# Main-loop reschedule of the GNN edge pipeline: PSUM banks reassigned, node selection double-buffered and moved ahead, engine steps reordered

A Trainium2 kernel in raw Bass, reviewed for correctness before it was run.

## The reference

~~~python
import numpy as np
import jax
import jax.numpy as jnp
def _softmax(x, axis=-1):
    return jax.nn.softmax(x, axis=axis)
def _gelu(x):
    return jax.nn.gelu(x, approximate=True)
def _silu(x):
    return jax.nn.silu(x)
def _sigmoid(x):
    return jax.nn.sigmoid(x)
def _layernorm(x, axis=-1, eps=1e-05):
    m = jnp.mean(x, axis=axis, keepdims=True)
    v = jnp.var(x, axis=axis, keepdims=True)
    return (x - m) / jnp.sqrt(v + eps)
def _scatter_add(tgt, idx, src, axis=0):
    return tgt.at[idx].add(src)
def _segment_sum(src, seg, n):
    return jax.ops.segment_sum(src, seg, n)
kernel_name = 'mk_gnn_preln_d1_gnn_r8_89997f'
def setup_inputs(seed: int=0):
    np.random.seed(seed)
    _w = jnp.asarray
    def _rec_inputs():
        import jax
        import jax.numpy as jnp
        _gk = jax.random.key(seed)
        x = -0.0009044 + 1 * jax.random.normal(jax.random.fold_in(_gk, 1), (12500, 32), jnp.float32)
        _s = jax.random.randint(jax.random.fold_in(_gk, 2), (200000,), 0, 12500, jnp.int32)
        _d = jax.random.randint(jax.random.fold_in(_gk, 3), (200000,), 0, 12500, jnp.int32)
        _loop = jnp.arange(12500, dtype=jnp.int32)
        src = jnp.concatenate([_s, _d, _loop])
        dst = jnp.concatenate([_d, _s, _loop])
        _o = jnp.argsort(dst, stable=True)
        src = src[_o]
        dst = dst[_o]
        edge_attr_32 = 0.000196303 + 1.00016 * jax.random.normal(jax.random.fold_in(_gk, 11), (412500, 32), jnp.float32)
        return (x, src, dst, edge_attr_32)
    x, src, dst, edge_attr_32 = _rec_inputs()
    def _L0_gnn_setup():
        import jax, jax.numpy as jnp
        import numpy as np
        N_NODES = 6250
        N_EDGES = 100000
        X_DIM = 32
        E_DIM = 32
        HID = 64
        OUT = 32
        key = jax.random.key(seed)
        ks = jax.random.split(key, 6)
        x = jax.random.normal(ks[0], (N_NODES, X_DIM), dtype=jnp.float32)
        edge_index = jax.random.randint(ks[1], (2, N_EDGES), 0, N_NODES, dtype=jnp.int64)
        edge_attr = jax.random.normal(ks[2], (N_EDGES, E_DIM), dtype=jnp.float32)
        in_dim = 2 * X_DIM + E_DIM
        W1 = jax.random.normal(ks[3], (in_dim, HID), dtype=jnp.float32) * (1.0 / np.sqrt(in_dim))
        b1 = jnp.zeros((HID,), dtype=jnp.float32)
        W2 = jax.random.normal(ks[4], (HID, OUT), dtype=jnp.float32) * (1.0 / np.sqrt(HID))
        b2 = jnp.zeros((OUT,), dtype=jnp.float32)
        return {'x': x, 'edge_index': edge_index, 'edge_attr': edge_attr, 'W1': W1, 'b1': b1, 'W2': W2, 'b2': b2}
    _L0_gnn_all = _L0_gnn_setup()
    _L0_gnn_in = {k: v for k, v in _L0_gnn_all.items() if k in ('W1', 'b1', 'W2', 'b2')}
    del _L0_gnn_all
    return {'x': x, 'src': src, 'dst': dst, 'edge_attr_32': edge_attr_32, 'L0_gnn_W1': _L0_gnn_in['W1'], 'L0_gnn_b1': _L0_gnn_in['b1'], 'L0_gnn_W2': _L0_gnn_in['W2'], 'L0_gnn_b2': _L0_gnn_in['b2']}
def reference(x, src, dst, edge_attr_32, L0_gnn_W1, L0_gnn_b1, L0_gnn_W2, L0_gnn_b2):
    import jax
    import jax.numpy as jnp
    def _L0_gnn_ref(x, edge_index, edge_attr, W1, b1, W2, b2):
        import jax, jax.numpy as jnp
        import numpy as np
        N_NODES = 6250
        N_EDGES = 100000
        X_DIM = 32
        E_DIM = 32
        HID = 64
        OUT = 32
        num_nodes = x.shape[0]
        rol, col = (edge_index[0], edge_index[1])
        e_feat = jnp.concatenate([x[rol], x[col], edge_attr], axis=-1)
        h = jax.nn.relu(e_feat @ W1 + b1)
        v = h @ W2 + b2
        x_cand = jax.ops.segment_max(v, col, num_segments=num_nodes)
        return jnp.maximum(x_cand, x[:, -v.shape[-1]:])
    edge_index = jnp.stack([src, dst])
    h = jnp.maximum(_layernorm(x, axis=-1), 0.0)
    x = x + _L0_gnn_ref(h, edge_index, edge_attr_32, L0_gnn_W1, L0_gnn_b1, L0_gnn_W2, L0_gnn_b2)
    return x
_drawn_inputs = setup_inputs
def setup_inputs(seed=0):
    import zlib
    import numpy as np
    out = dict(_drawn_inputs(seed))
    spreads = {'L0_gnn_b1': (0.0, 0.1), 'L0_gnn_b2': (0.0, 0.1)}
    factors = {}
    for name, (base, spread) in spreads.items():
        noise = np.random.default_rng([zlib.crc32(name.encode()), seed]).standard_normal(out[name].shape)
        drawn = base * np.exp(spread * noise) if base else spread * noise
        out[name] = jnp.asarray(drawn.astype(out[name].dtype))
    for name, factor in factors.items():
        out[name] = (out[name] * factor).astype(out[name].dtype)
    return out
~~~

## The kernel before

This version passed the check below.

Parts that the change does not touch are left out, as marked.

~~~python
from contextlib import ExitStack
import concourse.bass as bass
from concourse import mybir
F32 = mybir.dt.float32
F32R = mybir.dt.float32r
BF16 = mybir.dt.bfloat16
I32 = mybir.dt.int32
U32 = mybir.dt.uint32
ALU = mybir.AluOpType
ACT = mybir.ActivationFunctionType
AX = mybir.AxisListType
P = 128
Q = 4
COLS = 8
CE = P * COLS
RING = 8
FOUR = RING // 2
UNROLL = 2 * RING
TWO = 2
UP = UNROLL // TWO
IDX = 4 * RING
PRE = 5
GK = COLS - 1
LEAD = 2
SA = 14
SG = 7
ROUND = 1.5 * 2 ** 23
WIN = 64
ANY = P * Q
OUT_PART = 28
EPS = 1e-5
def gnn_layer(nc, x, src, dst, edge_attr, W1, b1, W2, b2, src_cols, dst_first, attr_rows, sel_rows, sel_cols, out):
    N, D = x.shape
    E = src.shape[0]
    HID = W1.shape[1]
    C = -(-E // CE)
    LAST = E - CE
    T = -(-N // P)
    TAIL = N - (T - 1) * P
    TG = -(-T // Q)
    NB = -(-C // P)
    NP_ROWS = T * P + WIN
    assert D == 32 and HID == 64 and W2.shape[1] == D and C % TWO == 1
    FULLP = N // T
    REST = N - FULLP * T
    assert FULLP < P and T == SA * SG
    CPAD = sel_rows.shape[0]
    SN = SA * D
    h_dram = nc.dram_tensor("h_rows", (N, D), F32, kind="Internal").ap()
    term_dram = nc.dram_tensor("term_rows", (NP_ROWS + 1, 2 * HID), F32, kind="Internal").ap()
    term_blocks = bass.AP(term_dram.tensor, 0, [[HID, 2], [2 * HID, NP_ROWS], [1, 2 * HID]])
    loc_dram = nc.dram_tensor("loc_rows", (2, C, ANY), BF16, kind="Internal").ap()
    keep_dram = nc.dram_tensor("keep_rows", (Q, C, 2 * P), BF16, kind="Internal").ap()
    key_dram = nc.dram_tensor("key_rows", (CPAD, P), F32, kind="Internal").ap()
# ... lines 55 to 57 left out
    with ctx:
        def sb(name, shape, dt=F32):
            return ctx.enter_context(nc.sbuf_tensor(name, shape, dt))
        def pb(name, shape=(P, 4 * P)):
            return ctx.enter_context(nc.psum_tensor(name, list(shape), F32))
        def sem(name):
            return ctx.enter_context(nc.semaphore(name))
# ... lines 65 to 82 left out
        key_i = sb("key_i", [P, SG], I32)
        off_i = sb("off_i", [P, SA], I32)
        off_place = sb("off_place", [P, SA])
        edge_hot = sb("edge_hot", [P, 2, 4 * P])
        end_hot = sb("end_hot", [P, 2, COLS, WIN], F32R)
# ... lines 88 to 121 left out
        loc_stage = staged[1].bitcast(BF16).rearrange("p (m e) -> p m e", m=2)
        keep_stage = staged[2].bitcast(BF16).rearrange("p (m q n) -> p m q n", m=2, q=Q)
        end_stage = staged[3].bitcast(BF16).rearrange("p (m e) -> p m e", m=2)
        any_feat = feat[:, 0, :, :].rearrange("p (r z a) d -> p r z a d", r=2, z=2)
        is_end = [staged[0], hidden[:].rearrange("p c r n -> p (c r n)")]
        result = feat[:].rearrange("p r c k -> p (r c k)")[:, 0:Q * TG * D].rearrange("p (t d) -> p t d", d=D)
        shared = dst_rows[:].rearrange("p b e -> p (b e)")
        LOCS, KEEPS = RING * ANY // 2, RING * P
        loc_ring = shared[:, 0:LOCS].bitcast(BF16).rearrange("p (r e) -> p r e", e=ANY)
        keep_ring = shared[:, LOCS:LOCS + KEEPS].bitcast(BF16).rearrange("p (r n) -> p r n", n=2 * P)
        key_ring = shared[:, LOCS + KEEPS:LOCS + 2 * KEEPS].bitcast(F32).rearrange("p (r e) -> p r e", e=P)
        any_dst = loc_ring[0:1, 0:2, :].rearrange("p r e -> p (r e)").bitcast(I32)
        ps_feat = pb("ps_feat")
        ps_hid = pb("ps_hid", (P, 2, 4 * P))
        ps_val = pb("ps_val")
        ps_turned = pb("ps_turned")
        ps_picked = pb("ps_picked")
        ps_iota = pb("ps_iota")
        ps_spare = pb("ps_spare")
        ps_flag = ps_turned[:, 2 * P:3 * P]
        ps_sel = ps_spare[:, 0:SN]
        ps_made = [ps_val, ps_spare]
        end_bank = [ps_feat[:], ps_hid[:, 0, :], ps_turned[:], ps_picked[:]]
        ps_place = ps_iota[:, 0:WIN]
        iota_view = ps_place.unsqueeze(1).broadcast_to([P, TWO * COLS, WIN])
        key_place = ps_iota[:, WIN:WIN + SG]
        fin_bank = [ps_feat[:], ps_hid[:, 0, :], ps_val[:], ps_spare[:]]
        PIECES = [(0, FULLP // 16 * 16), (FULLP // 16 * 16, FULLP)]
        s_names = """const_ready root_ready blocks_ready w_in row_pad pads dst_in firsts_in x_win_in
            cent_done sq_done var_ready std_ready norm_step h_even_done h_stored
            base_step fall_done keep_staged end_staged half_ready end_turned end_kept loc_staged stage_pad zeros_ready term_stored
            chunk_begun followed feat_turned feat_t_ready edge_hot_ready hid_sum hid_ready val_sum val_ready
            best_half run_ready ends_turned ends_ready ends_split pick_ready best_done best_zero
            check_step worst_ready flag_turned flag_ready
            fin_turned fin_max fin_step out_ready out_done
            key_pad key_in key_step key_made key_out off_step table_ready hots_made sel_sum sel_step sel_ready
            any_in any_gather_begun any_turned any_t_ready any_hid_sum any_hid_ready
            any_val_sum any_val_ready any_begun any_zero any_done any_all_done"""
        S = {n: sem(n) for n in s_names.split()}
        s_gather = [sem(f"gathered{r}") for r in range(UNROLL)]
        s_idx = [sem(f"idx_in{n}") for n in range(IDX // RING)]
        s_keep = [sem(f"keep_in{n}") for n in range(2)]
# ... lines 164 to 172 left out
        SPLIT = NP_ROWS - 3 * T * D // 2
        halves = [(0, T // 2), (T // 2, T)]
        NPART = FULLP + 1
# ... lines 176 to 178 left out
        PER_HALF = [16 * (sum(z > a for a, z in PIECES) + (REST > t0)) for t0, _ in halves]
        EVEN = sum(PER_HALF)
        attr = edge_attr.rearrange("e f -> (e f)")
        AW = 4 * P
        NBD = 4 + 2 + 2 + 2 * Q
        AUX = 16 * (2 + FOUR)
        NP, NG = -(-C // TWO), -(-C // FOUR)
        LOOPS = (NP - PRE) // UP
        TURN = 16 * GK
        def known(s):
            return isinstance(s, int)
        def later(i, n):
            return not known(i) or n > 0
        def steps(eng, step, after={}):
            for v in range(PRE):
# ... lines 194 to 196 left out
            with eng.Fori(0, LOOPS) as i:
                for u in range(UP):
                    step(i, PRE + u)
            for v in range(PRE + UP * LOOPS, NP):
                step(0, v)
        def wide(i, v):
            return min(TWO, C - TWO * v) if known(i) else TWO
        def is_chunk(i, c):
            return not known(i) or c < C
        def load_rows(eng, s, half, count):
# ... lines 207 to 238 left out
        def node_terms(eng, copy, par):
            groups = list(range(par, TG, 2))
            def take_turned(n):
                eng.wait_ge(s_ht_turned[par], n + 1)
                if n >= 2:
                    eng.wait_ge(s_term_made[par], n - 1)
                copy(turned_h[par][:, n % 2, :], ps_made[par][:, 0:P]).then_inc(s_ht_out[par], 1)
            take_turned(0)
            for n, g in enumerate(groups):
# ... lines 248 to 256 left out
        def _(sp):
# ... lines 258 to 333 left out
            sp.wait_ge(S["term_stored"], 16 * (1 + len(h_parts)))
            sp.wait_ge(S["check_step"], 2)
            sp.wait_ge(S["end_turned"], NB)
            sp.wait_ge(S["key_out"], 16 * -(-CPAD // P))
            for n in range(2):
                load_key(FOUR * n, n)
            for n in range(2):
                load_rows(sp, FOUR * n, n, FOUR)
                load_terms(FOUR * n, n, FOUR)
                load_keep(FOUR * n, n, FOUR)
            sp.wait_ge(S["hots_made"], 2)
            load_key(2 * FOUR, 0)
            def group(i, g):
                if is_chunk(i, FOUR * g + 3 * FOUR):
                    sp.wait_ge(S["hots_made"], i * UNROLL + 2 * g + 4)
                    load_key(i * (UNROLL * 2) + FOUR * g + 3 * FOUR, (g + 1) % 2)
                sp.wait_ge(S["hid_sum"], i * UNROLL + 2 * g + 2)
                if g % 2 == 0 and is_chunk(i, FOUR * g + 3 * RING):
                    load_idx(i * (UNROLL * 2 * COLS) + (FOUR * g + 3 * RING) * COLS, (g // 2 + 3) % 4)
                count = min(FOUR, C - FOUR * (g + 2)) if known(i) else FOUR
                load_terms(i * (UNROLL * 2) + FOUR * g + 2 * FOUR, g % 2, count)
                sp.wait_ge(S["run_ready"], i * UNROLL + 2 * g + 2)
                load_keep(i * (UNROLL * 2) + FOUR * g + 2 * FOUR, g % 2, count)
            with sp.Fori(0, (NG - 2) // 8) as i:
# ... lines 358 to 381 left out
        def _(pool):
            nc.gpsimd.memset(ident[:], 0.0).then_inc(S["const_ready"], 1)
            pool.wait_ge(S["const_ready"], 1)
            nc.gpsimd.affine_select(out=ident[:], in_=ident[:], compare_op=ALU.not_equal, fill=1.0, base=0,
                                    pattern=[[-1, P]], channel_multiplier=1).then_inc(S["const_ready"], 1)
            nc.gpsimd.iota(iota_i[:], pattern=[[1, WIN]], base=1, channel_multiplier=0).then_inc(S["const_ready"], 1)
            nc.gpsimd.iota(place_i[:], pattern=[[0, 1]], base=0, channel_multiplier=1).then_inc(S["const_ready"], 1)
            nc.gpsimd.iota(key_i[:], pattern=[[1, SG]], base=0, channel_multiplier=SG).then_inc(S["const_ready"], 1)
            nc.gpsimd.iota(off_i[:], pattern=[[1, SA]], base=0, channel_multiplier=0).then_inc(S["const_ready"], 1)
            pool.wait_ge(S["blocks_ready"], 2)
            for a in range(2):
                for z, row in enumerate((0, 2 * D)):
                    k = 2 * D * z + D * a
                    pool.dma_start(w1_blk[k:k + D, HID * a:HID * a + HID], W1[row:row + D, :]).then_inc(S["w_in"], 16)
                pool.dma_start(w2_blk[HID * a:HID * a + HID, D * a:D * a + D], W2).then_inc(S["w_in"], 16)
                pool.dma_start(b1_col[HID * a:HID * a + HID, :], b1.rearrange("(p a) -> p a", a=1)).then_inc(S["w_in"], 16)
            pool.wait_ge(S["pads"], 1)
            for t in range(Q):
                pool.dma_start(w1_dst[D * t:D * t + D, t, :], W1[D:2 * D, :]).then_inc(S["w_in"], 16)
                pool.dma_start(b2_col[D * t:D * t + D, :], b2.rearrange("(p a) -> p a", a=1)).then_inc(S["w_in"], 16)
            pool.wait_ge(S["h_stored"], EVEN)
            def follow(i, v, n):
                if n == 0 and (not known(i) or v >= 2):
                    pool.wait_ge(S["run_ready"], i * UNROLL + v - 1)
                elif n == 3:
                    pool.wait_ge(S["edge_hot_ready"], i * UNROLL + v + 1)
                elif n == 6:
                    pool.wait_ge(S["sel_ready"], i * IDX + TWO * v + 3)
                elif n == 9:
                    pool.wait_ge(S["hots_made"], i * UNROLL + v + 3)
                elif n == 11:
                    pool.wait_ge(S["sel_ready"], i * IDX + TWO * v + 4)
                else:
                    return
                pool.sem_inc(S["followed"], 1)
            def step(i, c):
                slot = c % UNROLL
                if c % RING == 0:
                    pool.wait_ge(s_idx[c // RING % 4], i * 16 + (c // IDX * 16 + 16))
                if c % TWO == 0 and (not known(i) or c >= UNROLL):
                    pool.wait_ge(S["feat_turned"], i * UNROLL + ((c - UNROLL) // TWO + 1))
                pool.sem_inc(S["chunk_begun"], 1)
                for k in range(GK):
                    if c >= TWO * LEAD or not known(i):
                        follow(i, c // TWO - LEAD, c % TWO * GK + k)
                    nc.gpsimd.indirect_dma_start(
                        feat[:, slot, k, :], None, h_dram,
                        bass.IndirectOffsetOnAxis(ap=idx[:, c % IDX, k:k + 1].bitcast(U32), axis=0),
                    ).then_inc(s_gather[slot], 16)
            begin = UNROLL + (C - UNROLL) % IDX
            for c in range(begin):
                step(0, c)
            with pool.Fori(0, (C - begin) // IDX) as i:
                for u in range(IDX):
                    step(i, begin + u)
            pool.wait_ge(S["flag_ready"], 1)
            with pool.If(pool.value_load(flag[0:1, 0:1], min_val=0, max_val=1)):
                def any_step(c, at):
                    pool.wait_ge(S["any_in"], c * 80 + 80)
                    pool.sem_inc(S["any_gather_begun"], 1)
                    for q in range(Q):
                        for n, to in enumerate((any_feat[:, q // 2, 0, q % 2, :], any_dst_h[:, D * q:D * q + D])):
# ... lines 444 to 446 left out
                            ).then_inc(s_any_gather[q], 16)
                any_steps(pool, any_step)
            pool.wait_ge(S["x_win_in"], 32)
            for i, (a, z) in enumerate(out_parts):
                pool.wait_ge(S["fin_step"], i + 1)
                if z == T:
                    nc.gpsimd.tensor_add(result[0:TAIL, T - 1, :], result[0:TAIL, T - 1, :], x_even[0:TAIL, T - 1, :])
# ... lines 454 to 457 left out
        def _(pe):
            pe.wait_ge(S["const_ready"], 2)
            pe.wait_ge(S["w_in"], 16 * NBD)
            def turn_h(g):
# ... lines 462 to 464 left out
                if g >= 2:
                    pe.wait_ge(s_ht_out[g % 2], g // 2)
                pe.transpose(ps_made[g % 2][:, 0:P], h_win[:, Q * g:Q * g + Q, :].rearrange("p t d -> p (t d)"),
                             ident[:]).then_inc(s_ht_turned[g % 2], 1)
            def turn_features(i, v):
                n = wide(i, v)
                pe.wait_ge(S["sel_ready"], i * UNROLL + TWO * v + n)
                for c in range(TWO * v, TWO * v + n):
                    slot = c % UNROLL
                    pe.wait_ge(s_gather[slot], i * TURN + (c // UNROLL * TURN + TURN))
                    for b in range(2):
                        to = 2 * P * (c % TWO) + P * b
                        mm = pe.transpose(ps_feat[:, to:to + P],
                                          feat[:, slot, Q * b:Q * b + Q, :].rearrange("p q d -> p (q d)"), ident[:])
                mm.then_inc(S["feat_turned"], 1)
            for g in range(2):
                turn_h(g)
            pe.wait_ge(S["half_ready"], 1)
            for b in range(NB):
# ... lines 484 to 487 left out
                for k in range(COLS):
                    mm = pe.matmul(end_bank[b % 2 * 2 + k // Q][:, P * (k % Q):P * (k % Q) + r],
                                   end_stage[0:r, b % 2, :].rearrange("r (p k) -> r k p", k=COLS)[:, k, :],
                                   ident_half[0:r, 0:r], start=True, stop=True)
                mm.then_inc(S["end_turned"], 1)
            for g in range(TG):
                pe.wait_ge(s_ht_out[g % 2], g // 2 + 1)
                if g >= 2:
                    pe.wait_ge(s_term_out[g % 2], g // 2)
                pe.matmul(ps_made[g % 2][:, 2 * P:4 * P], turned_h[g % 2][:, g // 2 % 2, :],
                          w1_dst[:].rearrange("p t k -> p (t k)"), start=True, stop=True
                          ).then_inc(s_term_made[g % 2], 1)
                if g + 2 < TG:
                    turn_h(g + 2)
            def select(i, c):
                pe.wait_ge(S["hots_made"], i * UP + c // TWO + 1)
                if not known(i) or c > 0:
                    pe.wait_ge(S["sel_step"], i * UNROLL + c)
                for g in range(SG):
                    for half in range(2):
                        mm = pe.matmul(ps_sel, key_hot[:, c // TWO % 2, g, P * (c % TWO):P * (c % TWO) + P],
                                       table[half][:, g, :], start=(g == 0 and half == 0),
                                       stop=(g == SG - 1 and half == 1))
                mm.then_inc(S["sel_sum"], 1)
            def first_layer(i, v):
                pe.wait_ge(S["edge_hot_ready"], i * UP + v + 1)
                pe.wait_ge(S["feat_t_ready"], i * UP + v + 1)
                for c in range(wide(i, v)):
                    slot = (TWO * v + c) % RING
                    pe.matmul(ps_hid[:, c, :], w1_blk[:], feat_t[:, slot, :], start=True, stop=False,
                              skip_group_check=True)
                    mm = pe.matmul(ps_hid[:, c, :], term_ring[:, slot, :], edge_hot[:, c, :],
                                   start=False, stop=True, skip_group_check=True)
                mm.then_inc(S["hid_sum"], 1)
            def second_layer(i, v):
                n = wide(i, v)
                pe.wait_ge(S["hid_ready"], i * UP + v + 1)
                for r in range(2):
                    mm = pe.matmul(ps_val[HID * r:HID * r + HID, 0:n * 2 * P], w2_blk[:], hidden[:, 0:n, r, :],
                                   start=True, stop=True, skip_group_check=True)
                mm.then_inc(S["val_sum"], 1)
            def turn_ends(i, v):
                if not later(i, v):
                    pe.wait_ge(S["check_step"], 7)
                pe.wait_ge(S["run_ready"], i * UP + v + 1)
                for c in range(wide(i, v)):
                    for b in range(2):
                        to = 2 * P * c + P * b
                        mm = pe.transpose(ps_turned[:, to:to + P], running[:, c, b, :], ident[:])
                mm.then_inc(S["ends_turned"], 1)
            def pick_ends(i, v):
                pe.wait_ge(S["ends_split"], i * UP + v + 1)
                for c in range(wide(i, v)):
                    for b in range(2):
                        for half in range(2):
                            mm = pe.matmul(ps_picked[:, Q * WIN * c:Q * WIN * c + Q * WIN], ends[half][:, c, b, :],
                                           end_hot[:, c, Q * b:Q * b + Q, :].rearrange("p q n -> p (q n)"),
                                           start=(b == 0 and half == 0), stop=(b == 1 and half == 1))
                mm.then_inc(S["pick_ready"], 1)
            def step(i, v):
                if later(i, v):
                    first_layer(i, v - 1)
                if later(i, v - 1):
                    turn_ends(i, v - 2)
                turn_features(i, v)
                if is_chunk(i, TWO * v + 2):
                    select(i, TWO * v + 2)
                if later(i, v):
                    second_layer(i, v - 1)
                if later(i, v - 1):
                    pick_ends(i, v - 2)
                if is_chunk(i, TWO * v + 3):
                    select(i, TWO * v + 3)
            def turn_worst():
                pe.wait_ge(S["worst_ready"], 1)
                pe.transpose(ps_flag[0:1, :], worst[:], ident[:]).then_inc(S["flag_turned"], 1)
            for par in range(2):
                pe.wait_ge(s_term_out[par], (TG + 1 - par) // 2)
            pe.wait_ge(S["table_ready"], 2)
            for c in range(TWO):
                select(0, c)
            steps(pe, step, {1: turn_worst})
            first_layer(0, NP - 1)
            turn_ends(0, NP - 2)
            second_layer(0, NP - 1)
            pick_ends(0, NP - 2)
            turn_ends(0, NP - 1)
            pick_ends(0, NP - 1)
            pe.wait_ge(S["flag_ready"], 1)
            with pe.If(pe.value_load(flag[0:1, 0:1], min_val=0, max_val=1)):
                def any_step(c, at):
                    for q in range(Q):
                        pe.wait_ge(s_any_gather[q], c * 32 + 32)
                    for k in range(2):
                        pe.transpose(ps_feat[:, P * k:P * k + P],
                                     any_feat[:, k, :, :, :].rearrange("p z a d -> p (z a d)"), ident[:])
                    pe.transpose(ps_turned[:, 0:P], any_dst_h[:], ident[:]).then_inc(S["any_turned"], 1)
                    pe.wait_ge(S["any_t_ready"], c * 2 + 2)
                    for k in range(2):
                        pe.matmul(ps_hid[:, 0, P * k:P * k + P], w1_blk[:], feat_t[:, 0, P * k:P * k + P],
                                  start=True, stop=False, skip_group_check=True)
                        mm = pe.matmul(ps_hid[:, 0, P * k:P * k + P],
                                       w1_dst[:, 2 * k:2 * k + 2, :].rearrange("p t k -> p (t k)"), running[:, 0, 0, :],
                                       start=False, stop=True, skip_group_check=True)
                    mm.then_inc(S["any_hid_sum"], 1)
                    pe.wait_ge(S["any_hid_ready"], c + 1)
                    for k in range(2):
                        mm = pe.matmul(ps_val[HID * k:HID * k + HID, 0:P], w2_blk[:],
                                       hidden[:, 0, 0, P * k:P * k + P], start=True, stop=True, skip_group_check=True)
                    mm.then_inc(S["any_val_sum"], 1)
                any_steps(pe, any_step)
                pe.wait_ge(S["any_all_done"], 1)
            pe.wait_ge(S["best_done"], 1)
            for g in range(TG):
                if g >= len(fin_bank):
                    pe.wait_ge(S["fin_max"], g - len(fin_bank) + 1)
                bank = fin_bank[g % len(fin_bank)]
                for t in range(Q * g, min(Q * g + Q, T)):
                    mm = pe.transpose(bank[:, P * (t % Q):P * (t % Q) + P], best[:, P * t:P * t + P], ident[:])
                mm.then_inc(S["fin_turned"], 1)
        @block.scalar
        def _(act):
# ... lines 610 to 617 left out
            nc.scalar.copy(table[0][:].rearrange("p g (f a) -> p g a f", f=D),
                           h_even.rearrange("p (g a) f -> p g a f", a=SA)).then_inc(S["table_ready"], 1)
            act.wait_ge(S["base_step"], 3)
            for b in range(NB):
# ... lines 622 to 624 left out
                for half in range(2):
                    mm = nc.scalar.activation(
                        loc_stage[0:r, b % 2, :].rearrange("r (a c b p) -> r b p c a", a=2, b=2, c=2)[:, half, :, :, :],
                        dst_rows[0:r, b, ANY * half:ANY * half + ANY].rearrange("r (p c a) -> r p c a", c=2, a=2),
                        ACT.Identity, bias=base[0:r, 1, b:b + 1])
                mm.then_inc(S["loc_staged"], 1)
            for b in range(NB):
                r = rows_of(b)
# ... lines 633 to 655 left out
            def take_features(i, v):
                n, slot = wide(i, v), TWO * v % RING
                act.wait_ge(S["feat_turned"], i * UP + v + 1)
                for r in range(2):
                    mm = nc.scalar.copy(feat_t[0:2 * D, slot:slot + n, 2 * P * r:2 * P * r + 2 * P],
                                        ps_feat[2 * D * r:2 * D * r + 2 * D, 0:2 * P * n]
                                        .rearrange("p (c e) -> p c e", c=n))
                mm.then_inc(S["feat_t_ready"], 1)
            def add_bias(i, v):
                n = wide(i, v)
# ... lines 666 to 686 left out
            with act.If(act.value_load(flag[0:1, 0:1], min_val=0, max_val=1)):
                def any_step(c, at):
                    act.wait_ge(S["any_turned"], c + 1)
                    nc.scalar.copy(feat_t[:, 0, 0:2 * P], ps_feat[:, 0:2 * P]).then_inc(S["any_t_ready"], 1)
                    nc.scalar.copy(running[:, 0, 0, :], ps_turned[:, 0:P]).then_inc(S["any_t_ready"], 1)
                    act.wait_ge(S["any_hid_sum"], c + 1)
                    nc.scalar.activation(hidden[:, 0, 0, :], ps_hid[:, 0, 0:2 * P],
# ... lines 694 to 699 left out
        def _(dve):
# ... lines 701 to 767 left out
            for b in range(NB):
# ... lines 769 to 796 left out
                for half in range(2):
                    lo = ANY * half
                    mm = nc.vector.scalar_tensor_tensor(
# ... lines 800 to 802 left out
                        op0=ALU.subtract, op1=ALU.mult)
                mm.then_inc(S["end_staged"], 1)
            nc.vector.tensor_reduce(places[:, 0, :], dst_rows[:, :, 0:Q], AX.X, ALU.min).then_inc(S["check_step"], 1)
            nc.vector.tensor_reduce(places[:, 1, :], dst_rows[:, :, CE - Q:CE], AX.X,
                                    ALU.max).then_inc(S["check_step"], 1)
            dve.wait_ge(S["check_step"], 2)
            nc.vector.tensor_tensor(places[:, 0, :], base[:, 0, :], places[:, 0, :],
                                    ALU.subtract).then_inc(S["check_step"], 1)
            nc.vector.tensor_tensor(places[:, 1, :], places[:, 1, :], base[:, 0, :],
                                    ALU.subtract).then_inc(S["check_step"], 1)
            dve.wait_ge(S["check_step"], 4)
            nc.vector.tensor_scalar(places[:, 1, :], places[:, 1, :], WIN - 1.0, None,
                                    ALU.subtract).then_inc(S["check_step"], 1)
            dve.wait_ge(S["check_step"], 5)
            nc.vector.tensor_reduce(wrong[:, NB:NB + 2], places[:], AX.X, ALU.max).then_inc(S["check_step"], 1)
            dve.wait_ge(S["check_step"], 6)
            nc.vector.tensor_reduce(worst[:], wrong[:], AX.X, ALU.max).then_inc(S["worst_ready"], 1)
            dve.wait_ge(S["const_ready"], 6)
# ... lines 821 to 827 left out
            def scan(i, v):
# ... lines 829 to 832 left out
                nc.vector.tensor_tensor_scan(running[:, 0:n, :, :].rearrange("p c b n -> p (c b n)"),
                                             keep_ring[:, slot:slot + n, :].rearrange("p c n -> p (c n)"),
                                             ps_val[:, 0:2 * P * n], 0.0, ALU.mult, ALU.max).then_inc(S["run_ready"], 1)
            def place_edges(i, v):
                n, slot = wide(i, v), TWO * v % RING
                if v % 2 == 0:
                    dve.wait_ge(s_aux[v // 2 % 2], i * (2 * AUX) + (v // 4 * AUX + AUX))
                if later(i, v):
                    dve.wait_ge(S["hid_sum"], i * UP + v)
                nc.vector.tensor_scalar(edge_hot[:, 0:n, :], loc_ring[:, slot:slot + n, :], place[:, 0:1], None,
                                        ALU.is_equal).then_inc(S["edge_hot_ready"], 1)
            def place_keys(i, v):
                slot = TWO * v % RING
                if v % 2 == 0:
                    dve.wait_ge(s_key[v // 2 % 2], i * 32 + (v // 4 * 16 + 16))
                nc.vector.tensor_tensor(
                    key_hot[:, v % 2, :, :],
                    key_ring[:, slot:slot + TWO, :].rearrange("p c e -> p (c e)").unsqueeze(1)
                    .broadcast_to([P, SG, TWO * P]),
                    key_place.unsqueeze(2).broadcast_to([P, SG, TWO * P]),
                    ALU.is_equal).then_inc(S["hots_made"], 1)
            def take_selected(i, c):
                if known(i) and c % TWO:
                    dve.wait_ge(S["sel_ready"], c)
                dve.wait_ge(S["sel_sum"], i * UNROLL + c + 1)
                nc.vector.scalar_tensor_tensor(
                    out=sel_tmp[:].rearrange("p (f a) -> p f a", a=SA),
                    in0=off_place[:].unsqueeze(1).broadcast_to([P, D, SA]),
                    scalar=offset[:, bass.ds(i * UNROLL + c, 1)],
                    in1=ps_sel.rearrange("p (f a) -> p f a", a=SA),
                    op0=ALU.is_equal, op1=ALU.mult).then_inc(S["sel_step"], 1)
                dve.wait_ge(S["sel_step"], i * UNROLL + c + 1)
                nc.vector.tensor_reduce(feat[:, c % UNROLL, GK, :], sel_tmp[:].rearrange("p (f a) -> p f a", a=SA),
                                        AX.X, ALU.add).then_inc(S["sel_ready"], 1)
            def place_ends(i, v):
                n, c = wide(i, v), TWO * v
                nc.vector.tensor_tensor(
                    end_hot[:, 0:n, :, :].rearrange("p c k n -> p (c k) n"), iota_view[:, 0:n * COLS, :],
                    (end_all[:, c:c + n, :] if known(i) else end_all[:, bass.ds(i * UNROLL + c, n), :])
                    .rearrange("p c k -> p (c k)").unsqueeze(2).broadcast_to([P, n * COLS, WIN]), ALU.is_equal)
            def split_ends(i, v):
                n = wide(i, v)
                dve.wait_ge(S["ends_ready"], i * UP + v + 1)
                flat = [ends[half][:, 0:n, :, :].rearrange("p c b n -> p (c b n)") for half in range(2)]
                nc.vector.tensor_tensor(flat[1], ps_turned[:, 0:2 * P * n], flat[0].bitcast(F32), ALU.subtract
                                        ).then_inc(S["ends_split"], 1)
            def keep_best(i, v):
                n = wide(i, v)
                dve.wait_ge(S["pick_ready"], i * UP + v + 1)
                if not later(i, v):
                    dve.wait_ge(S["best_zero"], 1)
                for c in range(n):
                    at = dve.value_load(firsts[0:1, bass.ds(i * UNROLL + TWO * v + c, 1)], min_val=0, max_val=N - 1)
                    if c > 0:
                        dve.wait_ge(S["best_half"], i * UP + v + 1)
                    for q in range(Q):
                        col = best[D * q:D * q + D, bass.ds(at, WIN)]
                        to = Q * WIN * c + WIN * q
                        mm = nc.vector.tensor_tensor(col, ps_picked[D * q:D * q + D, to:to + WIN], col, ALU.max)
                    if c == 0 and n > 1:
                        mm.then_inc(S["best_half"], 1)
                if known(i) and v == NP - 1:
                    mm.then_inc(S["best_done"], 1)
            def step(i, v):
                if later(i, v - 1):
                    scan(i, v - 2)
                    place_ends(i, v - 2)
                    split_ends(i, v - 2)
                place_edges(i, v)
                if is_chunk(i, TWO * v + 2):
                    take_selected(i, TWO * v + 2)
                if is_chunk(i, TWO * v + 4):
                    place_keys(i, v + 2)
                if later(i, v - 1):
                    keep_best(i, v - 2)
                if is_chunk(i, TWO * v + 3):
                    take_selected(i, TWO * v + 3)
                if known(i) and v == 1:
                    dve.wait_ge(S["term_stored"], 16 * (1 + len(h_parts)))
                    nc.vector.memset(term_stage, 0.0).then_inc(S["best_zero"], 1)
            def check():
                dve.wait_ge(S["flag_turned"], 1)
                nc.vector.tensor_reduce(flag_f[:], ps_flag[0:1, :], AX.X, ALU.max).then_inc(S["check_step"], 1)
                dve.wait_ge(S["check_step"], 7)
                nc.vector.tensor_scalar(flag[:], flag_f[:], 0.0, None, ALU.is_gt).then_inc(S["flag_ready"], 1)
            dve.wait_ge(S["const_ready"], 7)
            dve.wait_ge(S["off_step"], 5)
            dve.wait_ge(S["end_kept"], 2 * NB)
            dve.wait_ge(S["firsts_in"], 16)
            for v in range(2):
                place_keys(0, v)
            for c in range(TWO):
                take_selected(0, c)
            steps(dve, step, {1: check})
            scan(0, NP - 2)
            place_ends(0, NP - 2)
            split_ends(0, NP - 2)
            keep_best(0, NP - 2)
            scan(0, NP - 1)
            place_ends(0, NP - 1)
            split_ends(0, NP - 1)
            keep_best(0, NP - 1)
            dve.wait_ge(S["best_done"], 1)
            dve.wait_ge(S["flag_ready"], 1)
            with dve.If(dve.value_load(flag[0:1, 0:1], min_val=0, max_val=1)):
                nc.vector.memset(best[:], 0.0).then_inc(S["any_zero"], 1)
                dve.wait_ge(S["any_zero"], 1)
                dve.sem_inc(S["any_done"], 1)
                def any_step(c, at_):
# ... lines 942 to 953 left out
            for i, (a, z) in enumerate(out_parts):
                for g in range(a // Q, -(-z // Q)):
                    t1 = min(Q * g + Q, T)
                    dve.wait_ge(S["fin_turned"], g + 1)
                    bank = fin_bank[g % len(fin_bank)]
                    nc.vector.tensor_reduce(result[:, Q * g:t1, :],
                                            bank.rearrange("p (t q d) -> p t d q", q=Q, d=D)[:, 0:t1 - Q * g, :, :],
                                            AX.X, ALU.max).then_inc(S["fin_max"], 1)
                dve.wait_ge(S["fin_max"], -(-z // Q))
                nc.vector.tensor_tensor(result[:, a:z, :], result[:, a:z, :], h_win[:, a:z, :],
                                        ALU.max).then_inc(S["fin_step"], 1)
_OUT = "out_dram"
def kernel(x, src, dst, edge_attr_32, L0_gnn_W1, L0_gnn_b1, L0_gnn_W2, L0_gnn_b2):
# ... lines 967 to 984 left out
    for name, a in given.items():
        a = np.ascontiguousarray(a)
        arrays[name + "_in"] = a
        aps[name] = nc.dram_tensor(name + "_in", a.shape, mybir.dt.from_np(a.dtype), kind="ExternalInput").ap()
    aps["out"] = nc.dram_tensor(_OUT, arrays["x_in"].shape, F32, kind="ExternalOutput").ap()
# ... lines 990 to 993 left out
~~~

## The change

The change gives the selection matmuls two PSUM banks, so that TensorE can compute the source rows of later chunks while VectorE still reduces earlier ones. The second bank is gained by letting the transposed run ends share `ps_val` with the second layer's output and by moving the flag row into `ps_picked`. Selections run two pairs ahead and key one-hots three pairs ahead. The first layer of a pair moves into that pair's own step, and VectorE and the GpSimd pacing follow the new order.

~~~diff
--- before.py
+++ after.py
@@ -133,20 +133,20 @@
         any_dst = loc_ring[0:1, 0:2, :].rearrange("p r e -> p (r e)").bitcast(I32)
         ps_feat = pb("ps_feat")
         ps_hid = pb("ps_hid", (P, 2, 4 * P))
         ps_val = pb("ps_val")
-        ps_turned = pb("ps_turned")
         ps_picked = pb("ps_picked")
         ps_iota = pb("ps_iota")
-        ps_spare = pb("ps_spare")
-        ps_flag = ps_turned[:, 2 * P:3 * P]
-        ps_sel = ps_spare[:, 0:SN]
-        ps_made = [ps_val, ps_spare]
-        end_bank = [ps_feat[:], ps_hid[:, 0, :], ps_turned[:], ps_picked[:]]
+        ps_spare = [pb(f"ps_spare{n}") for n in range(2)]
+        ps_turned = ps_val
+        ps_flag = ps_picked[:, 2 * P:3 * P]
+        ps_sel = [bank[:, 0:SN] for bank in ps_spare]
+        ps_made = [ps_val, ps_spare[0]]
+        end_bank = [ps_feat[:], ps_hid[:, 0, :], ps_hid[:, 1, :], ps_picked[:]]
         ps_place = ps_iota[:, 0:WIN]
         iota_view = ps_place.unsqueeze(1).broadcast_to([P, TWO * COLS, WIN])
         key_place = ps_iota[:, WIN:WIN + SG]
-        fin_bank = [ps_feat[:], ps_hid[:, 0, :], ps_val[:], ps_spare[:]]
+        fin_bank = [ps_feat[:], ps_hid[:, 0, :], ps_val[:], ps_spare[0][:]]
         PIECES = [(0, FULLP // 16 * 16), (FULLP // 16 * 16, FULLP)]
         s_names = """const_ready root_ready blocks_ready w_in row_pad pads dst_in firsts_in x_win_in
             cent_done sq_done var_ready std_ready norm_step h_even_done h_stored
             base_step fall_done keep_staged end_staged half_ready end_turned end_kept loc_staged stage_pad zeros_ready term_stored
@@ -407,11 +407,11 @@
                     pool.wait_ge(S["edge_hot_ready"], i * UNROLL + v + 1)
                 elif n == 6:
                     pool.wait_ge(S["sel_ready"], i * IDX + TWO * v + 3)
                 elif n == 9:
-                    pool.wait_ge(S["hots_made"], i * UNROLL + v + 3)
-                elif n == 11:
                     pool.wait_ge(S["sel_ready"], i * IDX + TWO * v + 4)
+                elif n == 11 and (not known(i) or v >= 2):
+                    pool.wait_ge(S["best_half"], i * UNROLL + v - 1)
                 else:
                     return
                 pool.sem_inc(S["followed"], 1)
             def step(i, c):
@@ -500,13 +500,13 @@
                 if g + 2 < TG:
                     turn_h(g + 2)
             def select(i, c):
                 pe.wait_ge(S["hots_made"], i * UP + c // TWO + 1)
-                if not known(i) or c > 0:
-                    pe.wait_ge(S["sel_step"], i * UNROLL + c)
+                if not known(i) or c >= TWO:
+                    pe.wait_ge(S["sel_step"], i * UNROLL + c - 1)
                 for g in range(SG):
                     for half in range(2):
-                        mm = pe.matmul(ps_sel, key_hot[:, c // TWO % 2, g, P * (c % TWO):P * (c % TWO) + P],
+                        mm = pe.matmul(ps_sel[c % TWO], key_hot[:, c // TWO % 2, g, P * (c % TWO):P * (c % TWO) + P],
                                        table[half][:, g, :], start=(g == 0 and half == 0),
                                        stop=(g == SG - 1 and half == 1))
                 mm.then_inc(S["sel_sum"], 1)
             def first_layer(i, v):
@@ -526,17 +526,17 @@
                     mm = pe.matmul(ps_val[HID * r:HID * r + HID, 0:n * 2 * P], w2_blk[:], hidden[:, 0:n, r, :],
                                    start=True, stop=True, skip_group_check=True)
                 mm.then_inc(S["val_sum"], 1)
             def turn_ends(i, v):
-                if not later(i, v):
-                    pe.wait_ge(S["check_step"], 7)
                 pe.wait_ge(S["run_ready"], i * UP + v + 1)
                 for c in range(wide(i, v)):
                     for b in range(2):
                         to = 2 * P * c + P * b
                         mm = pe.transpose(ps_turned[:, to:to + P], running[:, c, b, :], ident[:])
                 mm.then_inc(S["ends_turned"], 1)
             def pick_ends(i, v):
+                if not later(i, v):
+                    pe.wait_ge(S["check_step"], 7)
                 pe.wait_ge(S["ends_split"], i * UP + v + 1)
                 for c in range(wide(i, v)):
                     for b in range(2):
                         for half in range(2):
@@ -544,34 +544,31 @@
                                            end_hot[:, c, Q * b:Q * b + Q, :].rearrange("p q n -> p (q n)"),
                                            start=(b == 0 and half == 0), stop=(b == 1 and half == 1))
                 mm.then_inc(S["pick_ready"], 1)
             def step(i, v):
-                if later(i, v):
-                    first_layer(i, v - 1)
                 if later(i, v - 1):
                     turn_ends(i, v - 2)
                 turn_features(i, v)
-                if is_chunk(i, TWO * v + 2):
-                    select(i, TWO * v + 2)
+                if later(i, v - 1):
+                    pick_ends(i, v - 2)
                 if later(i, v):
                     second_layer(i, v - 1)
-                if later(i, v - 1):
-                    pick_ends(i, v - 2)
-                if is_chunk(i, TWO * v + 3):
-                    select(i, TWO * v + 3)
+                first_layer(i, v)
+                for c in range(TWO * v + 2 * TWO, TWO * v + 3 * TWO):
+                    if is_chunk(i, c):
+                        select(i, c)
             def turn_worst():
                 pe.wait_ge(S["worst_ready"], 1)
                 pe.transpose(ps_flag[0:1, :], worst[:], ident[:]).then_inc(S["flag_turned"], 1)
             for par in range(2):
                 pe.wait_ge(s_term_out[par], (TG + 1 - par) // 2)
             pe.wait_ge(S["table_ready"], 2)
-            for c in range(TWO):
+            for c in range(2 * TWO):
                 select(0, c)
             steps(pe, step, {1: turn_worst})
-            first_layer(0, NP - 1)
             turn_ends(0, NP - 2)
+            pick_ends(0, NP - 2)
             second_layer(0, NP - 1)
-            pick_ends(0, NP - 2)
             turn_ends(0, NP - 1)
             pick_ends(0, NP - 1)
             pe.wait_ge(S["flag_ready"], 1)
             with pe.If(pe.value_load(flag[0:1, 0:1], min_val=0, max_val=1)):
@@ -851,16 +848,16 @@
                     .broadcast_to([P, SG, TWO * P]),
                     key_place.unsqueeze(2).broadcast_to([P, SG, TWO * P]),
                     ALU.is_equal).then_inc(S["hots_made"], 1)
             def take_selected(i, c):
-                if known(i) and c % TWO:
-                    dve.wait_ge(S["sel_ready"], c)
+                if c % TWO:
+                    dve.wait_ge(S["sel_ready"], i * UNROLL + c)
                 dve.wait_ge(S["sel_sum"], i * UNROLL + c + 1)
                 nc.vector.scalar_tensor_tensor(
                     out=sel_tmp[:].rearrange("p (f a) -> p f a", a=SA),
                     in0=off_place[:].unsqueeze(1).broadcast_to([P, D, SA]),
                     scalar=offset[:, bass.ds(i * UNROLL + c, 1)],
-                    in1=ps_sel.rearrange("p (f a) -> p f a", a=SA),
+                    in1=ps_sel[c % TWO].rearrange("p (f a) -> p f a", a=SA),
                     op0=ALU.is_equal, op1=ALU.mult).then_inc(S["sel_step"], 1)
                 dve.wait_ge(S["sel_step"], i * UNROLL + c + 1)
                 nc.vector.tensor_reduce(feat[:, c % UNROLL, GK, :], sel_tmp[:].rearrange("p (f a) -> p f a", a=SA),
                                         AX.X, ALU.add).then_inc(S["sel_ready"], 1)
@@ -896,18 +893,19 @@
             def step(i, v):
                 if later(i, v - 1):
                     scan(i, v - 2)
                     place_ends(i, v - 2)
-                    split_ends(i, v - 2)
                 place_edges(i, v)
                 if is_chunk(i, TWO * v + 2):
                     take_selected(i, TWO * v + 2)
-                if is_chunk(i, TWO * v + 4):
-                    place_keys(i, v + 2)
+                if later(i, v - 1):
+                    split_ends(i, v - 2)
+                if is_chunk(i, TWO * v + 3):
+                    take_selected(i, TWO * v + 3)
+                if is_chunk(i, TWO * v + 6):
+                    place_keys(i, v + 3)
                 if later(i, v - 1):
                     keep_best(i, v - 2)
-                if is_chunk(i, TWO * v + 3):
-                    take_selected(i, TWO * v + 3)
                 if known(i) and v == 1:
                     dve.wait_ge(S["term_stored"], 16 * (1 + len(h_parts)))
                     nc.vector.memset(term_stage, 0.0).then_inc(S["best_zero"], 1)
             def check():
@@ -922,8 +920,9 @@
             for v in range(2):
                 place_keys(0, v)
             for c in range(TWO):
                 take_selected(0, c)
+            place_keys(0, 2)
             steps(dve, step, {1: check})
             scan(0, NP - 2)
             place_ends(0, NP - 2)
             split_ends(0, NP - 2)
~~~

## The check

The check is the build for the chip, then a run in the instruction-level simulator with its race detector on. The run must end, and the outputs must be finite and agree with the reference within bounds. The ways it can end:

A. it passes
B. a data race: two accesses to the same memory (SBUF, PSUM or DRAM) that nothing orders, a PSUM bank conflict among them
C. a semaphore race: a wait that different increments can meet, or an increment or clear that is not ordered with a wait and can change what the wait sees
D. deadlock or hang: instructions wait on each other for ever, whether the build finds the cycle, the simulator stops, or the run times out
E. NaN or inf turns up in an output or on the way
F. wrong values: finite, but they differ from the reference by more than the check allows
G. a read of memory that was never written or still holds another tile's data, or an access out of bounds
H. the build refuses the kernel: no space, an operand or instruction that the hardware rules do not allow, or a check of the builder such as low-precision accumulation
I. the chip stops the program with an error

## The review, before the run

**PSUM budget.** Feat 1, hid 2, val 1, picked 1, iota 1 and spare 2 make eight banks. It fits.

**`ps_val` shared with `ps_turned`.**
- `turn_ends(v-2)` waits `run_ready >= v-1`, so `scan(v-2)` has finished reading.
- `second_layer(v-1)` follows `pick_ends(v-2)`, which waits `ends_split`. `split_ends` itself waits `ends_ready`, so both readers are done. Safe, including the new tail order.

**`ps_flag` in `ps_picked`.** `turn_worst` writes it after step 1, and `pick_ends(0)` waits `check_step >= 7`, the reduce that reads it. VectorE reaches `check` without needing `pick_ends(0)`. Safe.

**`end_bank[2]` in `ps_hid`.** `first_layer(0)` waits `edge_hot_ready`, and VectorE makes that only after `end_kept >= 2*NB`. Safe.

**`ps_sel` pair.** `select(c)` waits `sel_step >= c-1`, so the read of chunk c-2 in the same bank is complete. Chunks 0 and 1 need no wait. Safe.

**`key_hot`.** `place_keys(v+3)` overwrites pair v+1 after `take_selected(2v+3)` saw `sel_sum >= 2v+4`. PE wants `hots_made >= v+3` for pair v+2, made in VectorE step v-1. SP's key load for group g needs only pair 2g-3 placed. No cycle.

**`ps_hid`, `hidden`, `ps_feat`, `edge_hot`.** `first_layer(v)` follows `second_layer(v-1)`, which waited `hid_ready >= v`. `hidden` is rewritten only after `hid_sum` of v, issued behind that read. `ps_feat` is rewritten after `feat_t_ready >= v`. `place_edges(v)` waits `hid_sum >= v`. Safe.

**`running`, `ends`, `end_hot`, `best`.** The chain of `val_sum`, `ends_turned`, `ends_split` and `pick_ready` still orders each reuse.

**GpSimd pacing.** `best_half >= v-1` needs `keep_best(v-2)`, while the pool is at pair v+2. That needs gathers only through pair v. The last pair has width 1 and no `best_half` increment, but the largest such wait is v=198. No hang. No visible code waits on `followed`, whose count changes.

**`sel_tmp`, the least trusted place.** There is one buffer. `take_selected(c)` writes it with `scalar_tensor_tensor`, and a `tensor_reduce` then reads it and increments `sel_ready`. The next write needs `sel_ready >= c`. Odd chunks now wait explicitly: `if c % TWO: dve.wait_ge(S["sel_ready"], i * UNROLL + c)`.

Even chunks used to be covered through PE. `select(2v+2)` came after `turn_features(v)`, which waits `sel_ready >= 2v+2`, so `sel_sum` carried the ordering. Now `select(2v+2)` runs in PE step v-1, or in the prologue. It knows only `sel_ready >= 2v` or less, and its `sel_step` wait covers chunk 2v.

In steady state VectorE's own `best_half` wait in `keep_best` lies between an odd chunk and the next even one, and that covers the reduce. `keep_best` first runs in step 2, so the first trips need separate counting:
- c=2: `place_keys(0, 2)` and `place_edges(0)` follow reduce(1). They wait on `s_key` and `s_aux`, which are DMA loads independent of it. `sel_sum >= 3` comes from `select(2)`, which needs `hots_made >= 2` and `sel_step >= 1`. Nothing proves `sel_ready >= 2`.
- c=4: `place_keys(3)` has no wait, and `place_edges(1)` waits `hid_sum >= 1`, from a PE step that saw `sel_ready >= 2`. `select(4)` needs `sel_step >= 3`. Nothing proves `sel_ready >= 4`.
- c=6: `check()` waits its own `check_step >= 7` in between, so it is covered.

So the writes for chunks 2 and 4 overwrite `sel_tmp` with no semaphore behind the previous read. Both accesses are on VectorE, so the values probably survive. The existing odd-chunk wait guards exactly this write-after-read, which suggests the detector counts it. If the detector accepts engine order for a read followed by a write, the version passes.

**Numerics, shapes, dtypes.** The arithmetic is unchanged. Both selection banks use the same `SN` = 448 columns, which fit in one bank.

A 34%, B 55%, C 2%, D 4%, E 0.5%, F 2%, G 1%, H 1%, I 0.5%.

Forecast: B.

## The result

The version failed with a data race.

~~~text
RaceCondition: Single-core race (core 0)
WRITE(sel_tmp) without proper synchronization with prior op READ(sel_tmp) which is DVE instruction #108, but this WRITE is only synchronized with DVE instructions through #107.
Prior Instruction I-5000 : DVE TensorReduce wait:S[sel_step]>=2 out=[dt.float32@feat_set+480:[[4096, 128], [1, 32]]] in=[dt.float32@sel_tmp_set:[[448, 128], [14, 32], [1, 14]]] op=AluOpType.add axis=AxisListType.X  update:S[sel_ready]++1
Current Instruction I-5006 : DVE TensorScalarPtr wait:S[sel_sum]>=3 out=[dt.float32@sel_tmp_set:[[448, 128], [1, 448]]] in=[dt.float32@off_place_set:[[14, 128], [0, 32], [1, 14]], dt.float32@offset_set+2:[[408, 128], [1, 1]], dt.float32@ps_spare0_set:[[512, 128], [1, 448]]] op0=AluOpType.is_equal reverse0=False op1=AluOpType.mult reverse1=False apply_transpose=False is_tensor_scalar_addr=False is_scalar_tensor_tensor=True is_tensor_tensor_scan=False negate_second_output=False  update:S[sel_step]++1
~~~

## The repair

A later version passed the same check. Against the failing version:

~~~diff
--- before.py
+++ after.py
@@ -843,19 +843,19 @@
                 if v % 2 == 0:
                     dve.wait_ge(s_key[v // 2 % 2], i * 32 + (v // 4 * 16 + 16))
                 nc.vector.tensor_tensor(
                     key_hot[:, v % 2, :, :],
                     key_ring[:, slot:slot + TWO, :].rearrange("p c e -> p (c e)").unsqueeze(1)
                     .broadcast_to([P, SG, TWO * P]),
                     key_place.unsqueeze(2).broadcast_to([P, SG, TWO * P]),
                     ALU.is_equal).then_inc(S["hots_made"], 1)
             def take_selected(i, c):
-                if c % TWO:
+                if c % TWO or known(i) and c > 0:
                     dve.wait_ge(S["sel_ready"], i * UNROLL + c)
                 dve.wait_ge(S["sel_sum"], i * UNROLL + c + 1)
                 nc.vector.scalar_tensor_tensor(
                     out=sel_tmp[:].rearrange("p (f a) -> p f a", a=SA),
                     in0=off_place[:].unsqueeze(1).broadcast_to([P, D, SA]),
                     scalar=offset[:, bass.ds(i * UNROLL + c, 1)],
                     in1=ps_sel[c % TWO].rearrange("p (f a) -> p f a", a=SA),
                     op0=ALU.is_equal, op1=ALU.mult).then_inc(S["sel_step"], 1)
                 dve.wait_ge(S["sel_step"], i * UNROLL + c + 1)
~~~

## Why

**Fault.** `sel_tmp` is one buffer. In `take_selected(c)` a `scalar_tensor_tensor` writes it, then a `tensor_reduce` reads it and increments `sel_ready`. The write for chunk c must be ordered after the reduce of chunk c-1, which means `sel_ready >= c`. The changed code waits for that only on odd chunks: `if c % TWO:`.

**What ordered even chunks before.** The old code had no direct wait on even chunks either. PE supplied one. In the old PE step, `turn_features(i, v)` waited `pe.wait_ge(S["sel_ready"], i * UNROLL + TWO * v + n)`, and `select(i, TWO * v + 2)` came after it. For chunk 2 that is `sel_ready >= 2` in step 0, before `select(0, 2)`. When VectorE met `sel_sum >= 3`, it therefore learned that the reduce of chunk 1 was complete.

**What the change removed.** `for c in range(2 * TWO): select(0, c)` moves `select(0, 2)` into the prologue, ahead of any `turn_features`. Its waits there are `hots_made >= 2` and `sel_step >= 1`. Neither says anything about the reduce of chunk 1.

**The message, counted out.**
- The prior instruction waits `S[sel_step]>=2` and writes `feat_set+480`. A slot of `feat` is 8 x 32 = 256 elements, and 256 + `GK` x 32 = 256 + 224 = 480. This is the reduce of chunk 1.
- The current instruction waits `S[sel_sum]>=3`, reads `offset_set+2` and `ps_spare0_set`. This is the `scalar_tensor_tensor` of chunk 2.
- The last VectorE completion known at that point comes from `sel_step >= 2`, waited just before the reduce of chunk 1. It covers the chunk 1 `scalar_tensor_tensor`, which is #107. The reduce is #108, so the write is "only synchronized with DVE instructions through #107".
- Between the two come `place_keys(0, 2)` and `place_edges` of step 0. Their printed waits are on loads (`s_key`, `s_aux`), so neither adds knowledge of the reduce.

**Other trips.** By the same count chunk 4 is exposed: `select(0, 4)` waits `hots_made >= 3` and `sel_step >= 3`, and VectorE in step 1 waits only `hid_sum >= 1` before it. The tool stopped at the first race, so this one was not run on its own. Before chunk 6, `check()` waits on `check_step >= 7`, set by a VectorE instruction later than the reduce of chunk 5. From step 2 on, `keep_best` waits on its own `best_half`, set after the preceding odd reduce.

**Repair.** The single changed line, `if c % TWO or known(i) and c > 0:`, makes every chunk after 0 in the Python-unrolled trips wait `sel_ready >= c`. For chunk 2 that is `sel_ready >= 2`, which is the increment of #108. This is a real ordering edge, so it cures the race rather than hiding it. It covers chunks 2 and 4; on the other even unrolled chunks the wait is redundant by the count above.

Inside `Fori`, where `known(i)` is false, even chunks still have no direct wait. The repaired version passed, so the detector found no race there; the `best_half` chain is the ordering that the printed code shows. The bank reassignment, the new step order and the GpSimd pacing were left as they were. Moving `select` earlier took away the old ordering, but with the explicit wait the new order passes.

## On a chip

Nothing shown proves harm on a chip. The Trainium skill's VectorE page says a same-engine read-after-write without a semaphore was measured stale, and that one intervening VectorE op removed it. Here the hazard is a write after a read with two VectorE instructions between, so corruption looks unlikely, but no measurement of that case is given.

## The review in hindsight

The forecast was right, and the review named the buffer, the pair of instructions and the chunk the tool reported. The deciding step was to ask what had ordered even chunks before. It found the answer in another engine's code: "Even chunks used to be covered through PE." It then recounted the waits of `select(2)` in its new place.

It also counted the first trips apart from the steady state, because `keep_best` first runs in step 2. The repair agrees with that split: it adds waits only where `known(i)` holds and leaves the `Fori` trips to the `best_half` wait.

The 34% left for a pass rested on whether the detector counts a write after a read on one engine. The explicit odd-chunk wait in the version that passed pointed to the answer, as the review said. The tool settled it by counting the reduce as unsynchronized. The claim about chunk 4 is consistent with the repair but was not run separately.

## What to carry to other kernels

When a producer is moved earlier to run ahead, list every fact its semaphore used to carry to the consumer. A wait such as `sel_sum` may have been the only thing ordering reuse of a scratch buffer on the consumer's own engine. Count the first trips separately, since the steady state may be covered by a wait in a stage that has not started yet. Here the race detector did not accept program order on VectorE as ordering a write after an earlier read, so at each reuse of a single scratch buffer look for a semaphore path from its last reader or, as with `best_half` here, from a later compute instruction on that reader's engine, or, where one engine does both, for an explicit drain between the two.
